# A change to a kernel

A Trainium2 kernel in raw Bass. Each change is traced through the code before it is run; then its result is given, and at the end why.

## The inputs

The reference program's inputs, by name, type and shape:

~~~text
L0_attn_x: float32 [16, 512, 256]
L0_attn_wq: float32 [256, 256]
L0_attn_bq: float32 [256]
L0_attn_wk: float32 [256, 256]
L0_attn_bk: float32 [256]
L0_attn_wv: float32 [256, 256]
L0_attn_bv: float32 [256]
L0_attn_wbeta: float32 [256, 16]
L0_attn_bbeta: float32 [16]
L0_attn_wo: float32 [256, 256]
L0_attn_bo: float32 [256]
L0_attn_w1: float32 [256, 1024]
L0_attn_b1: float32 [1024]
L0_attn_w2: float32 [1024, 256]
L0_attn_b2: float32 [256]
L0_attn_ln1_scale: float32 [256]
L0_attn_ln2_scale: float32 [256]
L0_ffn_weight: float32 [256, 256]
L0_ffn_disha: float32 [64, 256]
~~~

## The kernel

This version passes the check below. Parts that the changes do not touch are left out, as marked.

~~~python
from contextlib import ExitStack
import concourse.bass as bass
from concourse import mybir
F32 = mybir.dt.float32
F16 = mybir.dt.float16
ALU = mybir.AluOpType
ACT = mybir.ActivationFunctionType
P = 128
B, S, D, H, FF = 16, 512, 256, 16, 1024
E = D // H
C = 32
CHUNKS = S // C
G4 = 4
BG = B // G4
KT = D // P
MT = FF // P
# ... lines 17 to 22 left out
RH = G4 // 2
HN = RH * P
# ... lines 25 to 27 left out
class Rota:
    def __init__(self, banks, filled, act_read, dve_read, phases, done):
        self.banks, self.sems = banks, (filled, act_read, dve_read)
# ... lines 31 to 33 left out
        for ph, fills in phases.items():
            counts = [[0, 0, 0] for _ in banks]
            for i, (name, kind) in enumerate(fills):
# ... lines 37 to 39 left out
                counts[b][1] += "A" in kind
# ... lines 41 to 43 left out
    def bank(self, name):
        return self.banks[self.at[name][1]]
    def count(self, name, which, p):
        ph, b, before, _, _ = self.at[name]
# ... lines 48 to 51 left out
    def on_free(self, name, p):
        _, b, _, last, _ = self.at[name]
        which = 1 if last[-1] == "A" else 2
        return self.sems[which][b], self.count(name, which, p)
    def on_filled(self, name, p):
        return self.sems[0][self.at[name][1]], self.count(name, 0, p) + 1
# ... lines 58 to 61 left out
    def filled(self, name):
        return self.sems[0][self.at[name][1]]
# ... lines 64 to 73 left out
def gated_delta_block(nc, A):
    x, out = A["L0_attn_x"], A["out"]
    ctx = ExitStack()
    with ctx:
# ... lines 78 to 92 left out
        b1_cols = sb("b1_cols", [P, MT])
        bias_in = sb("bias_in", [1, 2, D])
        bias_rows = sb("bias_rows", [1, 2, 2, D], F16)
        ones_row = sb("ones_row", [1, P], F16)
        wqkv = sb("wqkv", [P, 2, 3, KT, D], F16)
        wbeta = sb("wbeta", [P, 2, KT, P], F16)
        wo = sb("wo", [P, 2, KT, D], F16)
        w1 = sb("w1", [P, 2, KT, FF], F16)
        w2 = sb("w2", [P, 2, MT, D], F16)
        wffn = sb("wffn", [P, 2, KT, D], F16)
        xa = sb("xa", [P, G4, D])
# ... lines 104 to 121 left out
        regI = sb("regI", [P, 4 * part])
# ... lines 123 to 144 left out
        xd = sb("xd", [P, G4, D])
        rsd, nmr = sb("rsd", [P, 2, G4]), sb("nmr", [P, 2, G4])
        x1 = sb("x1", [P, G4, D])
# ... lines 148 to 150 left out
        gg = sb("gg", [P, 2, MT, HN], F16)
# ... lines 152 to 162 left out
        inv_ready = sem("inv_ready")
# ... lines 164 to 166 left out
        u_filled, uh_ready, ublk_ready = sem("u_filled"), sem("uh_ready"), sem("ublk_ready")
        ds_done, o_filled, oh_ready, o_ready = sem("ds_done"), sem("o_filled"), sem("oh_ready"), sem("o_ready")
        xd_loaded, lnx_ready, ssq_ready = sem("xd_loaded"), sem("lnx_ready"), sem("ssq_ready")
        sdr_ready, hs1_ready = sem("sdr_ready"), sem("hs1_ready")
        gl_ready, y_stats, sdy_ready = sem("gl_ready"), sem("y_stats"), sem("sdy_ready")
        hs2_ready, out_stored, xd_free = sem("hs2_ready"), sem("out_stored"), sem("xd_free")
        dve_step, pool_step = sem("dve_step"), sem("pool_step")
        pe_passed = sem("pe_passed")
        own, pown = Steps(), Steps()
        a_fills = [("hT0", "AV"), ("hT1", "AV"), ("k0", "A"), ("k1", "A"), ("q0", "AV"), ("q1", "AV"),
                   ("ks0", "A"), ("ks1", "A"), ("v0", "A"), ("v1", "A"), ("beta", "A"), ("kr0", "V"), ("kr1", "V")]
# ... lines 178 to 186 stand in the diff
                                 for w in ("_filled", "_act_read", "_dve_read")], phases, done)
        def floor0(v):
            return max(v, 0) if type(v) is int else v
        def before_cd(ph, c):
            if ph == "T":
                return [("D1", c), ("T", c), ("D2", floor0(c - 1))]
            t = c + (1 if ph == "D1" else 2)
            return [("D1", c + (ph == "D2")), ("T", min(t, CHUNKS) if type(t) is int else t), ("D2", c)]
        ra = rota("a", [ps[4], ps[5]], {"A": a_fills}, lambda ph, c: [("A", c)])
        rd = rota("d", [ps[6], ps[7]], {"D1": d1_fills, "T": t_fills, "D2": d2_fills}, before_cd)
        def tokens(ap, c, b):
            return ap.rearrange("(r b) t d -> b t r d", b=BG)[b, bass.ds(c * C, C), :, :]
        def mm3(out_, lh, rh, first, last=True, skip=False):
            passes = ((0, 0), (0, 1), (1, 0))
            for n, (a, b) in enumerate(passes):
                ins = nc.tensor.matmul(out_, lh(a), rh(b), start=first and n == 0,
                                       stop=last and n == 2, skip_group_check=skip)
            return ins
# ... lines 205 to 208 left out
        def sp_load_a(sp, c, first=False):
            if not first:
                sp.wait_ge(*ra.on_filled("hT1", c - 1))
# ... lines 212 to 223 left out
        def pe_turn(pe, a):
            for h in range(2):
                n = f"hT{h}"
                pe.wait_ge(hs_ready, a * G4 + (h + 1) * RH)
                pe.wait_ge(*ra.on_free(n, a))
                for r in range(RH):
                    for t in range(KT):
                        s = (r * KT + t) * P
                        ins = nc.tensor.transpose(ra.bank(n)[:, s:s + P],
                                                  xa[:, h * RH + r, t * P:(t + 1) * P], ident[:, :])
                ins.then_inc(ra.filled(n), 1)
        def pe_project(pe, a, w):
# ... lines 236 to 239 left out
            for g in range(KT):
                n = f"{w}{g}"
                pe.wait_ge(*ra.on_free(n, a))
                for t in range(KT):
                    ins = mm3(ra.bank(n)[:, :], lambda z: wqkv[:, z, wi, t, g * P:(g + 1) * P],
                              lambda z: hf[:, z, t, :], t == 0, t == KT - 1)
                ins.then_inc(ra.filled(n), 1)
        def pe_beta(pe, a):
            pe.wait_ge(*ra.on_free("beta", a))
            for t in range(KT):
                ins = mm3(ra.bank("beta")[:, :], lambda z: wbeta[:, z, t, :], lambda z: hf[:, z, t, :],
                          t == 0, t == KT - 1)
            ins.then_inc(ra.filled("beta"), 1)
        def pe_norms(pe, a):
            for g in range(KT):
                n = f"ks{g}"
                pe.wait_ge(*ra.on_act(f"k{g}", a))
                pe.wait_ge(*ra.on_free(n, a))
# ... lines 258 to 260 left out
                ins.then_inc(ra.filled(n), 1)
        def pe_norms_back(pe, a):
            for g in range(KT):
                n = f"kr{g}"
                pe.wait_ge(rn_ready, a * KT + g + 1)
                pe.wait_ge(*ra.on_free(n, a))
# ... lines 267 to 269 left out
                ins.then_inc(ra.filled(n), 1)
        def pe_gram(pe, a, r):
            pe.wait_ge(kblk_ready, a * G4 + r + 1)
            for g in range(KT):
                n = f"G{r}{g}"
                pe.wait_ge(*ra.on_free(n, a))
                for b in range(BG):
                    u = g * BG + b
                    ins = mm3(ra.bank(n)[:, b * P:(b + 1) * P],
                              lambda z: kblk[:, z, u, :, :].rearrange("p q t -> p (q t)"),
                              lambda z: kqm[:, z, u, :, :, :].rearrange("p h a t -> p (h a t)"), True)
                ins.then_inc(ra.filled(n), 1)
        def pe_lanes(pe, a):
            pe.wait_ge(*ra.on_act(f"G{G4 - 1}{KT - 1}", a))
            pe.wait_ge(*ra.on_act(f"G{G4 - 1}{KT - 2}", a))
            for i8 in range(4):
                n = f"LA{i8}"
                pe.wait_ge(*ra.on_free(n, a))
                pe.sem_inc(pe_passed, 1)
                for i in range(8):
                    for s in reversed(range(SEL)):
                        hp = slice(s * LN, (s + 1) * LN)
                        ins = turn64(ra.bank(n)[:, i * R64:(i + 1) * R64], gram[hp, :, i8 * 8 + i], hp)
                ins.then_inc(ra.filled(n), 1)
            pe.wait_ge(beta_ready, a + 1)
            pe.wait_ge(*ra.on_free("LB", a))
            pe.sem_inc(pe_passed, 1)
            for s in reversed(range(SEL)):
                hp = slice(s * LN, (s + 1) * LN)
                ins = turn64(ra.bank("LB")[:, 0:R64], beta_j[hp, :], hp)
            ins.then_inc(ra.filled("LB"), 1)
        def pe_t(pe, c):
            pe.wait_ge(inv_ready, c + 1)
            for i8 in range(4):
                n = f"TF{i8}"
                pe.wait_ge(*rd.on_free(n, c))
# ... lines 306 to 311 left out
                ins.then_inc(rd.filled(n), 1)
        def pe_ksqs(pe, c, k, r):
            pe.wait_ge(sblk_ready, c * G4 + r + 1)
            pe.wait_ge(o_ready, floor0(c * G4 + r - 1))
            for b in range(BG):
                for g in range(KT):
                    u = b * KT + g
                    t0 = (r * BG + b) * C
                    ins = mm3(xbank[r % 2][:, u * 2 * C:(u + 1) * 2 * C], lambda z: sblk[:, z, u, :],
                              lambda z: kq[:, z, k, :, g, t0:t0 + C], u == 0, u == BG * KT - 1, True)
            ins.then_inc(ksqs_done, 1)
        def pe_u(pe, c, r):
# ... lines 324 to 327 left out
            for b in range(BG):
                for g in range(KT):
                    for hh in range(HH):
                        u = (b * KT + g) * HH + hh
                        ins = mm3(ubank[:, u * E:(u + 1) * E],
# ... lines 333 to 335 left out
        def pe_s_and_o(pe, c, k, r):
            pe.wait_ge(ublk_ready, c * G4 + r + 1)
            pe.wait_ge(p_ready, c * G4 + r + 1)
            for b in range(BG):
                for g in range(KT):
                    for hh in range(HH):
                        u = (b * KT + g) * HH + hh
                        s = ((r * BG + b) * KT + g) * E
                        ins = mm3(state[:, s:s + E], lambda z: kjb[:, hh, z, g * BG + b, :],
                                  lambda z: uc[:, r % 2, z, u * E:(u + 1) * E], False, True, True)
            ins.then_inc(ds_done, 1)
            for b in range(BG):
                for g in range(KT):
                    for hh in range(HH):
                        s = (b * KT + g) * 2 * C + C
                        ins = mm3(xbank[r % 2][:, s:s + C], lambda z: ub[:, hh, z, b * KT + g, :],
                                  lambda z: pt[:, z, k, g, r * BG + b, hh, :], False, True, True)
            ins.then_inc(o_filled, 1)
        def add_row(out_, which):
            nc.tensor.matmul(out_, ones_row[:, :], bias_rows[:, 0, which, :], start=True, stop=False)
            nc.tensor.matmul(out_, ones_row[:, :], bias_rows[:, 1, which, :], start=False, stop=False)
        def pe_out_proj(pe, d):
            for h in range(2):
                n = f"x1{h}"
                pe.wait_ge(o_ready, d * G4 + (h + 1) * RH)
                pe.wait_ge(*rd.on_free(n, d))
                for r in range(RH):
                    add_row(rd.bank(n)[:, r * D:(r + 1) * D], 0)
                    for t in range(KT):
                        ins = mm3(rd.bank(n)[:, r * D:(r + 1) * D], lambda z: of[:, z, h * RH + r, t, :],
                                  lambda z: wo[:, z, t, :], False, t == KT - 1)
                ins.then_inc(rd.filled(n), 1)
        def pe_turn_d(pe, d, tag, ready):
            for h in range(2):
                n = f"{tag}{h}"
                pe.wait_ge(ready, d * G4 + (h + 1) * RH)
                pe.wait_ge(*rd.on_free(n, d))
                for r in range(RH):
                    for t in range(KT):
                        s = (r * KT + t) * P
# ... lines 376 to 384 stand in the diff
                    m = m2 * 2 + j
                    for t in range(KT):
# ... lines 387 to 402 stand in the diff
                pe.wait_ge(*rd.on_dve(f"h2{h}", d))
                pe.wait_ge(*rd.on_free(n, d))
                for r in range(RH):
                    s = (h * RH + r) * P
                    for t in range(KT):
                        ins = mm3(rd.bank(n)[:, r * D:(r + 1) * D], lambda z: hd[:, z, t, s:s + P],
                                  lambda z: wffn[:, z, t, :], t == 0, t == KT - 1)
                ins.then_inc(rd.filled(n), 1)
        def pe_chunk(pe, c, k, t=True, a=True, d=True):
            if a:
                pe_project(pe, c + 1, "k")
                pe_project(pe, c + 1, "q")
            if d:
                pe_out_proj(pe, c - 1)
            if a:
                pe_norms(pe, c + 1)
                pe_project(pe, c + 1, "v")
                pe_beta(pe, c + 1)
            if d:
# ... lines 422 to 454 stand in the diff
                pe_turn_d(pe, c - 1, "h2", hs2_ready)
            pe_u(pe, c, 3)
            if t:
                pe_turn(pe, c + 2)
            if d:
                pe_ffn(pe, c - 1)
            pe_s_and_o(pe, c, k, 3)
        def row_halves(bank):
            return bank[:, :].rearrange("p (r t n) -> p t r n", r=RH, t=KT)
        def col_halves(tile, z, h):
            return tile[:, z, :, h * HN:(h + 1) * HN].rearrange("p t (r n) -> p t r n", r=RH)
# ... lines 466 to 471 left out
        def act_turned(act, a):
            for h in range(2):
                n = f"hT{h}"
                act.wait_ge(*ra.on_filled(n, a))
                nc.scalar.activation(col_halves(hf, 0, h), row_halves(ra.bank(n)),
                                     ACT.Copy).then_inc(ra.act_read(n), 1)
        def act_keys(act, a):
            act.wait_ge(kn_split, a)
            for g in range(KT):
                n = f"k{g}"
                bias = qkv_bias[:, 0, g:g + 1]
                act.wait_ge(*ra.on_filled(n, a))
# ... lines 484 to 486 left out
        def act_queries(act, a, k):
            for g in range(KT):
                n = f"q{g}"
                act.wait_ge(*ra.on_filled(n, a))
                nc.scalar.activation(kq[:, 0, k, 1, g, :], ra.bank(n)[:, :], ACT.Identity,
                                     bias=qkv_bias[:, 1, g:g + 1]).then_inc(ra.act_read(n), 1)
        def act_norms(act, a):
            for g in range(KT):
                n = f"ks{g}"
                act.wait_ge(*ra.on_filled(n, a))
                nc.scalar.activation(sdk[:, g, :], ra.bank(n)[:, 0:G4 * 8], ACT.Sqrt).then_inc(ra.act_read(n), 1)
        def act_values(act, a, k):
            for g in range(KT):
                n = f"v{g}"
                act.wait_ge(*ra.on_filled(n, a))
                nc.scalar.activation(vf[:, k, g, :], ra.bank(n)[:, :], ACT.Identity,
                                     bias=qkv_bias[:, 2, g:g + 1]).then_inc(ra.act_read(n), 1)
        def act_beta(act, a):
            act.wait_ge(*ra.on_filled("beta", a))
            act.wait_ge(beta_ready, a)
            nc.scalar.activation(beta_f[:, :], ra.bank("beta")[:, :], ACT.Tanh, bias=beta_bias[:, 0:1],
                                 scale=0.5).then_inc(ra.act_read("beta"), 1)
        def act_keys_high(act, a, k):
# ... lines 510 to 516 stand in the diff
                src = ra.bank(n)[:, :].rearrange("p (b h s) -> p b h s", b=BG, h=HH)[:, :, :, 0:C]
# ... lines 518 to 523 stand in the diff
        def p_part(z, k, r):
            return pt[:, z, k, :, r * BG:(r + 1) * BG, :, :].rearrange("p g b h i -> p g (b h) i")
        def act_lanes(act, a):
            for i8 in range(4):
                n = f"LA{i8}"
                act.wait_ge(*ra.on_filled(n, a))
                nc.scalar.activation(al[:, i8 * 8:i8 * 8 + 8, :, :].rearrange("p i q j -> p (i q j)"),
                                     ra.bank(n)[:, :], ACT.Copy).then_inc(ra.act_read(n), 1)
            act.wait_ge(*ra.on_filled("LB", a))
            nc.scalar.activation(bl[:, :, :].rearrange("p q j -> p (q j)"), ra.bank("LB")[:, 0:R64],
                                 ACT.Copy).then_inc(ra.act_read("LB"), 1)
        def act_state(act, c):
            act.wait_ge(ds_done, c * G4)
            nc.scalar.activation(st[:, 0, :], state[:, :], ACT.Copy).then_inc(sh_ready, 1)
        def act_t(act, c):
            for i8 in range(4):
                n = f"TF{i8}"
                act.wait_ge(*rd.on_filled(n, c))
# ... lines 542 to 544 left out
        def act_t_blocks(act, c, r):
            act.wait_ge(u_filled, c * G4 + r)
            if r == 0:
                act.wait_ge(*rd.on_act("TF3", c))
# ... lines 549 to 558 left out
        def act_o(act, c, r, d):
            act.wait_ge(o_filled, c * G4 + r + 1)
            if d:
                act.wait_ge(*rd.on_filled(f"x1{r // RH}", c - 1))
# ... lines 563 to 571 left out
        def act_squares(act, d):
            for r in range(G4):
                act.wait_ge(*rd.on_dve(f"x1{r // RH}", d))
                nc.scalar.activation(ge[:, r // 2, r % 2, :], x1[:, r, :], ACT.Square,
                                     accum_out=ssq[:, r:r + 1]).then_inc(ssq_ready, 1)
            act.wait_ge(ssq_ready, (d + 1) * G4)
            nc.scalar.activation(sdr[:, :], ssq[:, :], ACT.Sqrt, bias=eps_rms[:, 0:1],
                                 scale=1.0 / D).then_inc(sdr_ready, 1)
        def act_turned_d(act, d, tag):
            for h in range(2):
                n = f"{tag}{h}"
# ... lines 583 to 590 stand in the diff
                    act.wait_ge(gl_ready, d * MT + h * 4 + m2 - 1)
                for j in range(2):
                    m = m2 * 2 + j
                    nc.scalar.activation(ge[:, m2 % 2, j, :], rd.bank(n)[:, j * HN:(j + 1) * HN],
                                         ACT.Gelu_apprx_tanh, bias=b1_cols[:, m:m + 1])
                    ins = nc.scalar.activation(gg[:, 0, m, :], rd.bank(n)[:, j * HN:(j + 1) * HN],
                                               ACT.Gelu_apprx_tanh, bias=b1_cols[:, m:m + 1])
                ins.then_inc(rd.act_read(n), 1)
        def act_norm_y(act, d):
            act.wait_ge(y_stats, d + 1)
            nc.scalar.activation(sdy[:, :], mv2[:, :, 1], ACT.Sqrt, bias=eps_ln[:, 0:1]).then_inc(sdy_ready, 1)
        def act_chunk(act, c, k, t=True, a=True, d=True):
            act_state(act, c)
            if a:
                act_keys(act, c + 1)
                act_queries(act, c + 1, 1 - k)
                act_norms(act, c + 1)
            if d:
                act_layer_norm(act, c - 1, 1 - k)
                act_squares(act, c - 1)
            if a:
                act_values(act, c + 1, 1 - k)
                act_beta(act, c + 1)
            if d:
# ... lines 615 to 644 stand in the diff
                act_norm1(act, c + 2)
            if d:
                act_norm_y(act, c - 1)
            if t:
                act_norm2(act, c + 2)
            act_o(act, c, 2, d)
            act_r(act, c, 3)
            if d:
                act_turned_d(act, c - 1, "h2")
            act_u(act, c, 3)
            if t:
                act_turned(act, c + 2)
            act_o(act, c, 3, d)
        V = nc.vector
# ... lines 659 to 720 left out
        def dve_keys(dve, a):
            for g in range(KT):
                n = f"kr{g}"
                dve.wait_ge(*ra.on_filled(n, a))
# ... lines 725 to 730 left out
        def dve_key_blocks(dve, a, k, r, first=False):
            if not (first and r == 0):
                dve.wait_ge(*ra.on_filled(f"G{(r - 1) % G4}1", a if r else a - 1))
            for z in range(2):
                src = kq[:, z, k, :, :, r * P:(r + 1) * P].rearrange("p w g (b t) -> p w g b t", b=BG)
                for hh in range(HH):
                    V.tensor_scalar(kqm[:, z, :, hh, :, :].rearrange("p (g b) w t -> p w g b t", g=KT), src,
                                    par_col[:, hh:hh + 1], None, ALU.mult)
            src = kq[:, :, k, 0, :, r * P:(r + 1) * P].rearrange("p z g (b t) -> p z g b t", b=BG)
            for q in range(Q4):
                ins = V.tensor_scalar(kblk[:, :, :, q, :].rearrange("p z (g b) t -> p z g b t", g=KT), src,
                                      quad_col[:, q:q + 1], None, ALU.mult)
            ins.then_inc(kblk_ready, 1)
        def dve_p_mask(dve, a, r):
            dve.wait_ge(p_ready, a * G4 + r)
            for g in range(KT):
                n = f"G{r}{g}"
                dve.wait_ge(*ra.on_act(n, a))
                src = ra.bank(n)[:, :].rearrange("p (u s) -> p u s", s=2 * C)[:, :, C:2 * C]
                V.tensor_tensor(ptmp[:, g, :, :], src, causal[:, :].unsqueeze(1).to_broadcast([P, BG * HH, C]),
                                ALU.mult).then_inc(ra.dve_read(n), 1)
        def dve_p_low(dve, a, k, r):
            dve.wait_ge(phi_ready, a * G4 + r + 1)
            V.tensor_tensor(p_part(1, k, r), ptmp[:, :, :, :], p_part(0, k, r), ALU.subtract).then_inc(p_ready, 1)
# ... lines 755 to 767 left out
        def dve_t(dve, c):
# ... lines 769 to 775 left out
            dve.wait_ge(*rd.on_dve("TF2", c))
            dve.wait_ge(*rd.on_dve("TF3", c))
# ... lines 778 to 821 left out
        def dve_x1(dve, d):
            dve.wait_ge(lnx_ready, d + 1)
            for h in range(2):
                n = f"x1{h}"
                dve.wait_ge(*rd.on_filled(n, d))
                rs = slice(h * RH, (h + 1) * RH)
                V.tensor_tensor(x1[:, rs, :], rd.bank(n)[:, :].rearrange("p (r d) -> p r d", r=RH), x1[:, rs, :],
                                ALU.add).then_inc(rd.dve_read(n), 1)
        def dve_rms(dve, d):
            dve.wait_ge(sdr_ready, d + 1)
            V.reciprocal(rdr[:, :], sdr[:, :]).then_inc(dve_step, own.one())
            V.tensor_tensor(xd[:, :, :], xd[:, :, :], x1[:, :, :], ALU.add).then_inc(dve_step, own.one())
            dve.wait_ge(dve_step, own.n)
            for r in range(G4):
                V.tensor_scalar(x1[:, r, :], x1[:, r, :], rdr[:, r:r + 1], None, ALU.mult).then_inc(hs1_ready, 1)
        def dve_turned_d(dve, d, tag):
            for h in range(2):
                n = f"{tag}{h}"
# ... lines 840 to 847 stand in the diff
                                ALU.subtract).then_inc(gl_ready, 1)
        def dve_y(dve, d, h):
            n = f"w2{h}"
            dve.wait_ge(*rd.on_filled(n, d))
            rs = slice(h * RH, (h + 1) * RH)
            V.tensor_tensor(xd[:, rs, :], rd.bank(n)[:, :].rearrange("p (r d) -> p r d", r=RH), xd[:, rs, :],
                            ALU.add).then_inc(rd.dve_read(n), 1)
            dve.wait_ge(*rd.on_dve(n, d))
            for r in range(h * RH, (h + 1) * RH):
                V.bn_stats(bn6d[:, r, :], xd[:, r, :]).then_inc(dve_step, own.one())
# ... lines 858 to 869 left out
        def dve_out(dve, d):
            for h in range(2):
                n = f"ff{h}"
                dve.wait_ge(*rd.on_filled(n, d))
                rs = slice(h * RH, (h + 1) * RH)
                V.tensor_tensor(xd[:, rs, :], rd.bank(n)[:, :].rearrange("p (r d) -> p r d", r=RH), xd[:, rs, :],
                                ALU.add).then_inc(rd.dve_read(n), 1)
        def dve_a(dve, a, k, first=False):
# ... lines 878 to 887 left out
            for r in range(G4):
                dve_key_blocks(dve, a, k, r, first)
                dve_p_mask(dve, a, r)
                dve_p_low(dve, a, k, r)
        def dve_chunk(dve, c, k, t=True, a=True, d=True):
# ... lines 893 to 902 left out
                if d:
                    dve.wait_ge(lnx_ready, l + 1)
                dve_keep_norm(dve, 1 - k)
            if d:
                dve_rms(dve, l)
            if a:
                dve_keys(dve, n)
                dve_beta(dve, n)
            if d:
                dve_turned_d(dve, l, "h1")
# ... lines 913 to 953 stand in the diff
            dve_r_low(dve, c, 2)
# ... lines 955 to 962 stand in the diff
                dve_y(dve, l, 1)
                dve_y_stats(dve, l)
            if t:
                dve_norm2(dve, c + 2)
            dve_kj(dve, c, k, 3)
            if d:
                dve_y_norm(dve, l)
            if t:
                dve_norm3(dve, c + 2)
            dve_o(dve, c, 2)
            dve_r(dve, c, k, 3)
            dve_r_low(dve, c, 3)
            if d:
                dve_turned_d(dve, l, "h2")
            dve_u(dve, c, 3)
            if t:
                dve_turned(dve, c + 2)
            if d:
                dve_out(dve, l)
            dve_o(dve, c, 3)
        def pool_inverse(pool, a):
            g = nc.gpsimd
            pool.wait_ge(*ra.on_act("LA3", a))
            pool.wait_ge(*ra.on_act("LA2", a))
            pool.wait_ge(*ra.on_act("LB", a))
            beta_i = bl[:, :, :].rearrange("p q i -> p i q")
            g.tensor_tensor(al[:, :, :, :], al[:, :, :, :], beta_i.unsqueeze(3).to_broadcast([P, C, Q2, C]),
                            ALU.mult).then_inc(pool_step, pown.one())
            g.memset(tl[:, :, :, :].rearrange("p i q m -> p (i q m)"), 0.0).then_inc(pool_step, pown.one())
            pool.wait_ge(pool_step, pown.n)
            tflat = tl[:, :, :, :].rearrange("p i q m -> p (i q m)")
            for q in range(Q2):
                diag = tflat[:, q * C:q * C + (C - 1) * (Q2 * C + 1) + 1:Q2 * C + 1]
                ins = g.tensor_copy(diag, bl[:, q, :])
            ins.then_inc(pool_step, pown.one())
            pool.wait_ge(pool_step, pown.n)
            for j in range(C - 1):
                rows, cols = C - 1 - j, j + 1
                tmp = prod[:, 0:rows * Q2 * cols].rearrange("p (i q m) -> p i q m", i=rows, q=Q2)
                shape = [P, rows, Q2, cols]
                g.tensor_tensor(tmp, al[:, j + 1:C, :, j:j + 1].to_broadcast(shape),
                                tl[:, j:j + 1, :, 0:cols].to_broadcast(shape), ALU.mult).then_inc(pool_step, pown.one())
                pool.wait_ge(pool_step, pown.n)
                dst = tl[:, j + 1:C, :, 0:cols]
                last = g.tensor_tensor(dst, dst, tmp, ALU.subtract)
                if j == C - 2:
                    last.then_inc(inv_ready, 1)
                else:
                    last.then_inc(pool_step, pown.one())
                    pool.wait_ge(pool_step, pown.n)
        stage_a, stage_t = regI[:, 0:2 * part], regI[:, 2 * part:4 * part]
        w1_in = stage_a[:, 0:KT * FF].rearrange("p (t n) -> p t n", t=KT)
        w2_in = stage_a[:, KT * FF:KT * FF + MT * D].rearrange("p (t n) -> p t n", t=MT)
        sq_in = stage_t[:, 0:6 * KT * D].rearrange("p (w t n) -> p w t n", w=6, t=KT)
        dish = stage_t[:, 3072:3072 + D]
# ... lines 1018 to 1021 left out
        loads = [(w1_in, rows(A["L0_attn_w1"])), (w2_in, rows(A["L0_attn_w2"])),
                 (sq_in[:, 0], rows(A["L0_attn_wk"])), (sq_in[:, 1], rows(A["L0_attn_wq"])),
                 (sq_in[:, 2], rows(A["L0_attn_wv"])), (sq_in[:, 3], rows(A["L0_attn_wo"])),
                 (sq_in[:, 4], rows(A["L0_ffn_weight"])), (wb_in, rows(A["L0_attn_wbeta"])),
                 (dish[0:R64, :], A["L0_ffn_disha"]), (dish[R64:P, :], A["L0_ffn_disha"]),
                 (ln_cols[:, 0, :], A["L0_attn_ln1_scale"].rearrange("(t p) -> p t", p=P)),
                 (ln_cols[:, 1, :], A["L0_attn_ln2_scale"].rearrange("(t p) -> p t", p=P)),
                 (b1_cols[:, :], A["L0_attn_b1"].rearrange("(t p) -> p t", p=P)),
                 (bias_in[:, 0, :], A["L0_attn_bo"].rearrange("(a n) -> a n", a=1)),
                 (bias_in[:, 1, :], A["L0_attn_b2"].rearrange("(a n) -> a n", a=1))]
        for i, w in enumerate(("bk", "bq", "bv")):
            loads.append((qkv_bias[:, i, :], A[f"L0_attn_{w}"].rearrange("(t p) -> p t", p=P)))
        bb = A["L0_attn_bbeta"].rearrange("(g q h a) -> g q h a", g=KT, q=Q4, a=1)
# ... lines 1035 to 1057 left out
        def _(pool):
# ... lines 1059 to 1090 left out
            g.tensor_tensor(par_col[:, :], head_col[:, 0, :], head_col[:, 1, :], ALU.add).then_inc(pool_step, pown.one())
            for q in range(2, Q4):
                pool.wait_ge(pool_step, pown.n)
                g.tensor_tensor(par_col[:, :], par_col[:, :], head_col[:, q, :],
                                ALU.add).then_inc(pool_step, pown.one())
            hb = hc.unsqueeze(2).to_broadcast([P, 8, E])
            g.tensor_copy(head_mask[:, :, :], hb)
            g.tensor_copy(quad_mask[:, :, :], quad_col[:, :].unsqueeze(2).to_broadcast([P, Q4, E])
                          ).then_inc(setup_pool, 1)
            pool.wait_ge(setup_act, 1)
            pool.wait_ge(setup_dve, 3)
            pool.wait_ge(pool_step, pown.n)
            pool.sem_clear(pool_step)
            pown.n = 0
            pool_inverse(pool, 0)
            pool_inverse(pool, 1)
            pool.wait_ge(pool_step, pown.n)
            pool.sem_clear(pool_step)
            pown.n = 0
            with pool.Fori(1, CHUNKS // 2) as p:
                pool_inverse(pool, p * 2)
                pool_inverse(pool, p * 2 + 1)
                pool.wait_ge(pool_step, pown.n)
                pool.sem_clear(pool_step)
                pown.n = 0
        @block.scalar
        def _(act):
            act.wait_ge(setup_dve, 2)
# ... lines 1119 to 1122 left out
            nc.scalar.activation(bias_rows[:, 0, :, :], bias_in[:, :, :], ACT.Copy)
            nc.scalar.activation(wbeta[:, 0, :, :], wb_pad, ACT.Copy)
            nc.scalar.activation(w1[:, 0, :, :], w1_in, ACT.Copy)
            nc.scalar.activation(w2[:, 0, :, :], w2_in, ACT.Copy).then_inc(setup_act, 1)
            act_norm1(act, 0)
            act_norm2(act, 0)
            act_turned(act, 0)
            act_keys(act, 0)
            act_queries(act, 0, 0)
            act_norms(act, 0)
            act_values(act, 0, 0)
# ... lines 1134 to 1140 stand in the diff
            act_turned(act, 1)
            act_chunk(act, 0, 0, d=False)
            with act.Fori(1, CHUNKS // 2 - 1) as p:
                act_chunk(act, p * 2 - 1, 1)
                act_chunk(act, p * 2, 0)
            act_chunk(act, CHUNKS - 3, 1)
            act_chunk(act, CHUNKS - 2, 0, t=False)
            act_chunk(act, CHUNKS - 1, 1, t=False, a=False)
            last = CHUNKS - 1
# ... lines 1150 to 1157 stand in the diff
        def _(pe):
            pe.wait_ge(setup_pool, 2)
            pe.wait_ge(w_loaded, 16 * (len(loads) + len(late)))
            nc.tensor.matmul(state[:, :], kjb[:, 0, 0, 0, :], kjb[:, 0, 0, 0:4, :].rearrange("p u n -> p (u n)"),
                             start=True, stop=True)
            for t in range(KT):
                for o in range(KT):
                    ins = nc.tensor.transpose(ps[4][:, (t * KT + o) * P:(t * KT + o + 1) * P],
                                              sq_in[:, 4, o, t * P:(t + 1) * P], ident[:, :])
            ins.then_inc(setup_pe, 1)
            pe.wait_ge(setup_dve, 3)
# ... lines 1169 to 1175 left out
            for r in range(G4):
                pe_gram(pe, 0, r)
            pe_lanes(pe, 0)
            pe_turn(pe, 1)
            pe_chunk(pe, 0, 0, d=False)
            with pe.Fori(1, CHUNKS // 2 - 1) as p:
                pe_chunk(pe, p * 2 - 1, 1)
                pe_chunk(pe, p * 2, 0)
            pe_chunk(pe, CHUNKS - 3, 1)
            pe_chunk(pe, CHUNKS - 2, 0, t=False)
            pe_chunk(pe, CHUNKS - 1, 1, t=False, a=False)
            last = CHUNKS - 1
# ... lines 1188 to 1195 stand in the diff
        def _(dve):
            dve.wait_ge(w_loaded, 16 * (len(loads) + len(late)))
            dve.wait_ge(setup_pool, 2)
            V.tensor_scalar(beta_bias[:, :], beta_bias[:, :], 0.5, None, ALU.mult)
            V.memset(wb_pad.rearrange("p t h -> p (t h)"), 0.0).then_inc(dve_step, own.one())
            n = own.n
            dve.wait_ge(dve_step, n)
            for t in range(KT):
                for w in range(3):
                    V.tensor_scalar(sq_in[:, w, t, :], sq_in[:, w, t, :], ln_cols[:, 0, t:t + 1], None, ALU.mult)
                V.tensor_scalar(w1_in[:, t, :], w1_in[:, t, :], ln_cols[:, 1, t:t + 1], None, ALU.mult)
# ... lines 1207 to 1212 left out
            for t in range(KT):
                ins = V.tensor_tensor(sq_in[:, 5, t, :], ps[4][:, t * D:(t + 1) * D], dish, ALU.add)
# ... lines 1215 to 1223 left out
            V.tensor_tensor(w2[:, 1, :, :], w2_in, w2[:, 0, :, :], ALU.subtract).then_inc(setup_dve, 1)
# ... lines 1225 to 1233 left out
            with dve.Fori(1, CHUNKS // 2 - 1) as p:
                dve_chunk(dve, p * 2 - 1, 1)
                dve_chunk(dve, p * 2, 0)
                dve.wait_ge(dve_step, own.n)
                dve.sem_clear(dve_step)
                own.n = 0
            dve_chunk(dve, CHUNKS - 3, 1)
            dve_chunk(dve, CHUNKS - 2, 0, t=False)
            dve_chunk(dve, CHUNKS - 1, 1, t=False, a=False)
            last = CHUNKS - 1
# ... lines 1244 to 1252 stand in the diff
            dve_turned_d(dve, last, "h2")
            dve_out(dve, last)
_INS = ['L0_attn_x', 'L0_attn_wq', 'L0_attn_bq', 'L0_attn_wk', 'L0_attn_bk', 'L0_attn_wv', 'L0_attn_bv',
        'L0_attn_wbeta', 'L0_attn_bbeta', 'L0_attn_wo', 'L0_attn_bo', 'L0_attn_w1', 'L0_attn_b1', 'L0_attn_w2',
        'L0_attn_b2', 'L0_attn_ln1_scale', 'L0_attn_ln2_scale', 'L0_ffn_weight', 'L0_ffn_disha']
def kernel(**inputs):
    import numpy as _np
    import concourse.bacc as _bacc
    from concourse import mybir as _mybir
    from concourse.bass_utils import run_bass_kernel_spmd as _run
# ... lines 1263 to 1272 left out
~~~

## The check

Each version is built for the chip and then run in the instruction-level simulator with its race detector on. The run must end, and the outputs must be finite and agree with the reference within bounds. A version can fail by a data race, a semaphore race, a deadlock, NaN or inf, wrong values, a read of memory that it has not written, or a refusal by the build. The simulator fills memory that was never written with NaN and refuses most reads of bytes that still belong to an earlier tile.

## Change 1, to the kernel above

~~~diff
--- before.py
+++ after.py
@@ -178,9 +178,8 @@
         a_fills += [(f"G{r}{g}", "AV") for r in range(G4) for g in range(KT)]
         a_fills += [(f"LA{i}", "A") for i in range(4)] + [("LB", "A")]
         d1_fills = [("x10", "V"), ("x11", "V"), ("h10", "AV"), ("h11", "AV")] + [(f"w10{m}", "A") for m in range(4)]
-        d1_fills += [("w20", "V")]
         t_fills = [(f"TF{i}", "AV") for i in range(4)]
-        d2_fills = [(f"w11{m}", "A") for m in range(4)] + [("w21", "V"), ("h20", "AV"), ("h21", "AV"),
+        d2_fills = [("w20", "V")] + [(f"w11{m}", "A") for m in range(4)] + [("w21", "V"), ("h20", "AV"), ("h21", "AV"),
                                                            ("ff0", "V"), ("ff1", "V")]
         def rota(tag, banks, phases, done):
             return Rota(banks, *[[sem(f"{tag}{w}{i}") for i in range(len(banks))]
@@ -376,9 +375,9 @@
                         ins = nc.tensor.transpose(rd.bank(n)[:, s:s + P], x1[:, h * RH + r, t * P:(t + 1) * P],
                                                   ident[:, :])
                 ins.then_inc(rd.filled(n), 1)
-        def pe_w1(pe, d, h):
+        def pe_w1(pe, d, h, fills):
             pe.wait_ge(*rd.on_dve(f"h1{h}", d))
-            for m2 in range(4):
+            for m2 in fills:
                 n = f"w1{h}{m2}"
                 pe.wait_ge(*rd.on_free(n, d))
                 for j in range(2):
@@ -387,16 +386,17 @@
                         ins = mm3(rd.bank(n)[:, j * HN:(j + 1) * HN], lambda z: w1[:, z, t, m * P:(m + 1) * P],
                                   lambda z: hd[:, z, t, h * HN:(h + 1) * HN], t == 0, t == KT - 1)
                 ins.then_inc(rd.filled(n), 1)
-        def pe_w2(pe, d, h):
+        def pe_w2(pe, d, h, r):
             n = f"w2{h}"
-            pe.wait_ge(*rd.on_free(n, d))
-            pe.wait_ge(gl_ready, d * MT + (h + 1) * 4)
-            for r in range(RH):
-                add_row(rd.bank(n)[:, r * D:(r + 1) * D], 1)
-                for m in range(MT):
-                    ins = mm3(rd.bank(n)[:, r * D:(r + 1) * D], lambda z: gg[:, z, m, r * P:(r + 1) * P],
-                              lambda z: w2[:, z, m, :], False, m == MT - 1)
-            ins.then_inc(rd.filled(n), 1)
+            if r == 0:
+                pe.wait_ge(*rd.on_free(n, d))
+                pe.wait_ge(gl_ready, d * MT + (h + 1) * 4)
+            add_row(rd.bank(n)[:, r * D:(r + 1) * D], 1)
+            for m in range(MT):
+                ins = mm3(rd.bank(n)[:, r * D:(r + 1) * D], lambda z: gg[:, z, m, r * P:(r + 1) * P],
+                          lambda z: w2[:, z, m, :], False, m == MT - 1)
+            if r == RH - 1:
+                ins.then_inc(rd.filled(n), 1)
         def pe_ffn(pe, d):
             for h in range(2):
                 n = f"ff{h}"
@@ -422,33 +422,34 @@
                 pe_turn_d(pe, c - 1, "h1", hs1_ready)
             if a:
                 pe_norms_back(pe, c + 1)
-            if d:
-                pe_w1(pe, c - 1, 0)
+            for r in range(G4):
+                if a:
+                    pe_gram(pe, c + 1, r)
+                if d:
+                    pe_w1(pe, c - 1, 0, [r])
             if a:
-                pe_gram(pe, c + 1, 0)
-            if d:
-                pe_w2(pe, c - 1, 0)
-            if a:
-                pe_gram(pe, c + 1, 1)
+                pe_lanes(pe, c + 1)
             pe_t(pe, c)
             pe_ksqs(pe, c, k, 0)
-            if a:
-                pe_gram(pe, c + 1, 2)
+            if d:
+                pe_w2(pe, c - 1, 0, 0)
             pe_u(pe, c, 0)
-            if a:
-                pe_gram(pe, c + 1, 3)
+            if d:
+                pe_w2(pe, c - 1, 0, 1)
             pe_s_and_o(pe, c, k, 0)
             pe_ksqs(pe, c, k, 1)
-            if a:
-                pe_lanes(pe, c + 1)
+            if d:
+                pe_w1(pe, c - 1, 1, [0, 1])
             pe_u(pe, c, 1)
+            if d:
+                pe_w1(pe, c - 1, 1, [2, 3])
             pe_s_and_o(pe, c, k, 1)
             pe_ksqs(pe, c, k, 2)
             if d:
-                pe_w1(pe, c - 1, 1)
+                pe_w2(pe, c - 1, 1, 0)
             pe_u(pe, c, 2)
             if d:
-                pe_w2(pe, c - 1, 1)
+                pe_w2(pe, c - 1, 1, 1)
             pe_s_and_o(pe, c, k, 2)
             pe_ksqs(pe, c, k, 3)
             if d:
@@ -510,7 +511,7 @@
             for g in range(KT):
                 act.wait_ge(*ra.on_dve(f"kr{g}", a))
                 nc.scalar.activation(kq[:, 0, k, 0, g, :], kraw[:, g, :], ACT.Copy).then_inc(knhi_ready, 1)
-        def act_gram(act, a, k, r):
+        def act_gram(act, a, r):
             for g in range(KT):
                 n = f"G{r}{g}"
                 act.wait_ge(*ra.on_filled(n, a))
@@ -518,6 +519,7 @@
                 dst = gram.rearrange("p (b g h) i -> p b g h i", b=B, g=KT)
                 nc.scalar.activation(dst[:, r * BG:(r + 1) * BG, g, :, :], src,
                                      ACT.Copy).then_inc(ra.act_read(n), 1)
+        def act_p_high(act, a, k, r):
             act.wait_ge(*ra.on_dve(f"G{r}0", a))
             act.wait_ge(*ra.on_dve(f"G{r}1", a))
             nc.scalar.activation(p_part(0, k, r), ptmp[:, :, :, :], ACT.Copy).then_inc(phi_ready, 1)
@@ -583,8 +585,8 @@
                 act.wait_ge(*rd.on_filled(n, d))
                 nc.scalar.activation(col_halves(hd, 0, h), row_halves(rd.bank(n)),
                                      ACT.Copy).then_inc(rd.act_read(n), 1)
-        def act_gelu(act, d, h):
-            for m2 in range(4):
+        def act_gelu(act, d, h, fills):
+            for m2 in fills:
                 n = f"w1{h}{m2}"
                 act.wait_ge(*rd.on_filled(n, d))
                 if h or m2 >= 2:
@@ -615,30 +617,30 @@
                 act_turned_d(act, c - 1, "h1")
             if a:
                 act_keys_high(act, c + 1, 1 - k)
-            if d:
-                act_gelu(act, c - 1, 0)
+            for r in range(G4):
+                if a:
+                    act_gram(act, c + 1, r)
+                if d:
+                    act_gelu(act, c - 1, 0, [r])
+                if a:
+                    act_p_high(act, c + 1, 1 - k, r)
             if a:
-                act_gram(act, c + 1, 1 - k, 0)
-                act_gram(act, c + 1, 1 - k, 1)
+                act_lanes(act, c + 1)
             act_t(act, c)
             act_t_blocks(act, c, 0)
             act_r(act, c, 0)
-            if a:
-                act_gram(act, c + 1, 1 - k, 2)
             act_u(act, c, 0)
-            if a:
-                act_gram(act, c + 1, 1 - k, 3)
             act_t_blocks(act, c, 1)
             act_o(act, c, 0, d)
             act_r(act, c, 1)
-            if a:
-                act_lanes(act, c + 1)
+            if d:
+                act_gelu(act, c - 1, 1, [0, 1])
             act_u(act, c, 1)
             act_t_blocks(act, c, 2)
+            if d:
+                act_gelu(act, c - 1, 1, [2, 3])
             act_o(act, c, 1, d)
             act_r(act, c, 2)
-            if d:
-                act_gelu(act, c - 1, 1)
             act_u(act, c, 2)
             act_t_blocks(act, c, 3)
             if t:
@@ -840,8 +842,8 @@
                 dve.wait_ge(*rd.on_act(n, d))
                 V.tensor_tensor(col_halves(hd, 1, h), row_halves(rd.bank(n)), col_halves(hd, 0, h),
                                 ALU.subtract).then_inc(rd.dve_read(n), 1)
-        def dve_gelu(dve, d, h):
-            for m2 in range(4):
+        def dve_gelu(dve, d, h, fills):
+            for m2 in fills:
                 dve.wait_ge(*rd.on_act(f"w1{h}{m2}", d))
                 ms2 = slice(m2 * 2, m2 * 2 + 2)
                 V.tensor_tensor(gg[:, 1, ms2, :], ge[:, m2 % 2, :, :], gg[:, 0, ms2, :],
@@ -913,41 +915,35 @@
             if a:
                 dve_keys_low(dve, n, 1 - k)
                 dve_key_blocks(dve, n, 1 - k, 0)
-            if d:
-                dve_gelu(dve, l, 0)
-            if a:
-                dve_key_blocks(dve, n, 1 - k, 1)
-                dve_p_mask(dve, n, 0)
-            if d:
-                dve_y(dve, l, 0)
-            if a:
-                dve_p_low(dve, n, 1 - k, 0)
-                dve_key_blocks(dve, n, 1 - k, 2)
-                dve_p_mask(dve, n, 1)
+            for r in range(G4):
+                if a:
+                    if r + 1 < G4:
+                        dve_key_blocks(dve, n, 1 - k, r + 1)
+                    dve_p_mask(dve, n, r)
+                if d:
+                    dve_gelu(dve, l, 0, [r])
+                if a:
+                    dve_p_low(dve, n, 1 - k, r)
             dve_t(dve, c)
             dve_t_blocks(dve, c, 0)
             dve_r(dve, c, k, 0)
-            if a:
-                dve_p_low(dve, n, 1 - k, 1)
             dve_r_low(dve, c, 0)
-            if a:
-                dve_key_blocks(dve, n, 1 - k, 3)
-                dve_p_mask(dve, n, 2)
             dve_s_blocks(dve, c, 1)
             dve_u(dve, c, 0)
-            if a:
-                dve_p_low(dve, n, 1 - k, 2)
-                dve_p_mask(dve, n, 3)
             dve_t_blocks(dve, c, 1)
+            if d:
+                dve_y(dve, l, 0)
             dve_kj(dve, c, k, 1)
             dve_o(dve, c, 0)
             dve_r(dve, c, k, 1)
-            if a:
-                dve_p_low(dve, n, 1 - k, 3)
             dve_r_low(dve, c, 1)
             dve_s_blocks(dve, c, 2)
+            if d:
+                dve_gelu(dve, l, 1, [0, 1])
             dve_u(dve, c, 1)
             dve_t_blocks(dve, c, 2)
+            if d:
+                dve_gelu(dve, l, 1, [2, 3])
             dve_kj(dve, c, k, 2)
             dve_o(dve, c, 1)
             dve_r(dve, c, k, 2)
@@ -955,8 +951,6 @@
             dve_s_blocks(dve, c, 3)
             if t:
                 dve_norm1(dve, c + 2)
-            if d:
-                dve_gelu(dve, l, 1)
             dve_u(dve, c, 2)
             dve_t_blocks(dve, c, 3)
             if d:
@@ -1134,7 +1128,8 @@
             act_beta(act, 0)
             act_keys_high(act, 0, 0)
             for r in range(G4):
-                act_gram(act, 0, 0, r)
+                act_gram(act, 0, r)
+                act_p_high(act, 0, 0, r)
             act_lanes(act, 0)
             act_norm1(act, 1)
             act_norm2(act, 1)
@@ -1150,8 +1145,8 @@
             act_layer_norm(act, last, 1)
             act_squares(act, last)
             act_turned_d(act, last, "h1")
-            act_gelu(act, last, 0)
-            act_gelu(act, last, 1)
+            act_gelu(act, last, 0, range(4))
+            act_gelu(act, last, 1, range(4))
             act_norm_y(act, last)
             act_turned_d(act, last, "h2")
         @block.tensor
@@ -1188,8 +1183,9 @@
             pe_out_proj(pe, last)
             pe_turn_d(pe, last, "h1", hs1_ready)
             for h in range(2):
-                pe_w1(pe, last, h)
-                pe_w2(pe, last, h)
+                pe_w1(pe, last, h, range(4))
+                pe_w2(pe, last, h, 0)
+                pe_w2(pe, last, h, 1)
             pe_turn_d(pe, last, "h2", hs2_ready)
             pe_ffn(pe, last)
         @block.vector
@@ -1244,9 +1240,9 @@
             dve_x1(dve, last)
             dve_rms(dve, last)
             dve_turned_d(dve, last, "h1")
-            dve_gelu(dve, last, 0)
+            dve_gelu(dve, last, 0, range(4))
             dve_y(dve, last, 0)
-            dve_gelu(dve, last, 1)
+            dve_gelu(dve, last, 1, range(4))
             dve_y(dve, last, 1)
             dve_y_stats(dve, last)
             dve_y_norm(dve, last)
~~~

### Trace

1. The hunks in order.
 - Rota "d": `("w20", "V")` moves from the end of `d1_fills` to the front of `d2_fills`. This touches ps[6], ps[7] and their counts.
 - `pe_w1` takes a list of fills, and `pe_w2` takes one `r`. Bank `w2h`, `gg` and `gl_ready` are touched.
 - `pe_chunk`: the four `pe_gram` calls, `pe_w1(.., 0, [r])` and `pe_lanes(pe, c + 1)` now all stand before `pe_t(pe, c)`. The w2 and second-half w1 work spreads over the recurrence steps.
 - `act_gram` is split into `act_gram` and `act_p_high`, and `act_gelu` takes a list.
 - `act_chunk`: gram, gelu, p_high and `act_lanes(act, c + 1)` now stand before `act_t(act, c)`.
 - `dve_gelu` takes a list, and `dve_chunk` is reordered to match.
 - The prologue and tail calls are adapted.

2. Rota "d". D1 now has 8 fills, T has 4 and D2 has 10. The bank rule stands in left-out lines; if it is index modulo two, w20 follows TF2 on one bank and w110 follows TF3 on the other. PE order in a chunk is x1, h1, w10m, TF, w20, w11m, w21, h2, ff. That is D1, T, D2, as `before_cd` counts it. In the tail no T stands between D1(15) and D2(15). Could w20 then overwrite w102 before ACT has read it, since its `on_free` follows a "V" kind? `pe.wait_ge(gl_ready, d * MT + (h + 1) * 4)` asks 15*8+4 = 124, which needs all four w10 subtracts. Each of those follows `dve.wait_ge(*rd.on_act(f"w1{h}{m2}", d))`. The bank is free.

3. Splitting `pe_w2`. r = 0 writes columns 0..255 and ends with stop at m = 7. r = 1 opens with `add_row(..., start=True)`. By the Trainium skill's PSUM page, a start clears the bank's written bits but not the data, and the r = 0 group is already complete. Between the halves stands `pe_u`, which writes `ubank`. The single `then_inc` sits on the last matmul of r = 1, so the filled count stays one per fill.

4. Does the earlier gelu of half 1 overwrite `gg` while w20 reads it? `pe_w1(pe, c - 1, 1, [0, 1])` follows both halves of w20 on PE. The skill's TensorE page states that matmuls complete in program order. ACT waits on the fill of w110 before writing `gg[:, 0, m, :]`, and DVE waits on ACT. The w20 reads are over by then. The `ge` slot reuse needs d*8 + h*4 + m2 - 1, which counts the subtract two fills earlier, so it holds for the sliced calls too.

5. Can the new loop over r deadlock? Take r = 0. PE fills G00 and G01, then w100. DVE passes `dve_key_blocks(.., 1)` on G01 filled, and `dve_p_mask(0)` waits for ACT's copies. ACT does gram 0, gelu 0, then `act_p_high`, which waits for that mask. DVE's gelu 0 waits for ACT's gelu, and p_low waits for phi. PE's gram 1 needs kblk and mask 0, both already on their way. r = 1 and 2 repeat this, and ACT's gelu at m2 = 2 asks d*8+1, met by DVE's gelu 0. At r = 3 no key block follows. `pe_lanes` then needs ACT's G30 and G31, mask 3 and `beta_ready`; `dve_beta` stands earlier on DVE. No cycle shows.

6. `act_lanes` writes `al` and `bl`, neither of which has a chunk index: `al[:, i8 * 8:i8 * 8 + 8, :, :]`. Their reader is `pool_inverse(pool, a)`. It multiplies `al` in place, then for j = 0..30 reads `al[:, j + 1:C, :, j:j + 1]`, and it reads `bl` for the diagonal. What orders the rewrite for chunk c+1 after inverse c?

 Before the change, `act_lanes(c + 1)` followed `act_t(c)`. That waits on `rd.on_filled("TFn", c)`, PE fills TF only after `pe.wait_ge(inv_ready, c + 1)`, and `inv_ready` comes from the last instruction of inverse c. That chain was the order.

7. After the change both `pe_lanes(pe, c + 1)` and `act_lanes(act, c + 1)` stand before `pe_t(pe, c)` and `act_t(act, c)`. Take c = 0. The prologue runs `act_lanes(0)`, and Pool starts inverse 0 once LA2, LA3 and LB are read. ACT goes on with norm 1, keys, queries, gram 0..3 of chunk 1, then `act_lanes(1)`. Its waits are `ra.on_filled("LA0", 1)` and so on. PE's LA fills wait for ACT's G30 and G31 and for `ra.on_free`, whose counters are ACT and DVE reads, and the LB fill also for `beta_ready`. None of these is incremented by Pool.

 Does earlier chunk-0 work imply inverse 0 complete? `act_state` asks `ds_done` >= 0, and no d work exists at c = 0. The gram path runs from x and the weights alone. `pe.sem_inc(pe_passed, 1)` is an increment, and neither `act_lanes` nor `pool_inverse`, both printed in full, waits on it. So ACT's writes of `al` and `bl` for chunk 1 are unordered against Pool's reads for chunk 0.

8. In a middle chunk, c = 5, the state comes from chunk 4, which needed inverse 4 only. `inv_ready` >= 6 is asked at `pe_t(pe, 5)`, after the lanes of chunk 6. The same gap stands. At c = 15, `a=False` and no lanes run.

9. A second overlap follows on `tl`. Inverse c+1 starts with `g.memset(tl...)` after waiting only for LA3, LA2 and LB of c+1. Those reads used to come after the TF fills of c. Now `pe_t(c)` comes later on PE, and its consumers are not waited for by Pool. The exact source operand of `pe_t` is in left-out lines 306 to 311, so this one stays probable. The fault on `al` does not need it.

10. The remaining places. `gram` is rewritten by ACT for a+1 after G fills that follow `pe_lanes(a)` on PE, so it stays ordered. `ptmp` is guarded by `p_ready` and `phi_ready`. `pt` is indexed by `1 - k`, so the earlier p_low touches the other half from the chunk in use.

11. Weighing. The rota move, the w2 split and the gelu slices hold, and no wait cycle appears. The lanes moved ahead of the only wait tying ACT to Pool's inverse, so `al` and `bl` are rewritten with nothing ordering them after Pool's reads. This is met in the first chunk on any schedule as a missing order, and wrong values would only follow from it. The forecast is a data race on `al`, between ACT's copy and Pool's multiply.

Verdict before the run: it fails with a data race (chance of passing: 4 in 100).

### Result

The version failed with a data race.

~~~text
RaceCondition: Single-core race (core 0)
WRITE(regI) without proper synchronization with prior op READ(regI) which is Pool instruction #34, but this WRITE is only synchronized with Pool instructions through #29.
Prior Instruction I-364 :  PL TensorTensor wait:S[pool_step]>=3 out=[dt.float32@prod_set:[[512, 128], [1, 62]]] in=[dt.float32@regI_set+64:[[8192, 128], [32, 62]], dt.float32@regI_set+2048:[[8192, 128], [0, 31], [32, 2]]] op=AluOpType.mult  update:S[pool_step]++1
Current Instruction I-1059 : ACT Activation wait:S[a_filled1]>=24 out=[dt.float32@regI_set:[[8192, 128], [1, 512]]] in=[dt.float32@ps5_set:[[512, 128], [1, 512]], 0, 1, 0] func=ActivationFunctionType.Copy  update:S[a_act_read1]++1
~~~

## Trying a fix

Steps 6 and 7 found this fault. I-1059 is ACT's chunk-1 copy of LA0 into `al` at `regI` offset 0; I-364, Pool #34, is inverse 0's j = 0 multiply reading `al` at +64, while ACT is ordered only through #29. Lanes directly behind the T step restore order for `al`, `bl` and `tl`.

~~~diff
--- before.py
+++ after.py
@@ -428,7 +428,7 @@
                 if d:
                     pe_w1(pe, c - 1, 0, [r])
+            pe_t(pe, c)
             if a:
                 pe_lanes(pe, c + 1)
-            pe_t(pe, c)
             pe_ksqs(pe, c, k, 0)
             if d:
@@ -625,7 +625,7 @@
                 if a:
                     act_p_high(act, c + 1, 1 - k, r)
+            act_t(act, c)
             if a:
                 act_lanes(act, c + 1)
-            act_t(act, c)
             act_t_blocks(act, c, 0)
             act_r(act, c, 0)
~~~

`act_t(c)` waits for the TF fills, which follow `inv_ready` >= c + 1 on PE, so the lane copies come after inverse c and after PE's TF work. Both rotas keep their fill order, so no count changes. `dve_t` needs nothing from the lanes, so no wait cycle appears. What remains is a second fault in the reordered w2 and gelu work or in left-out lines; the printed waits cover those, and passing is likely. Chance of passing: 88 in 100.

The patched version passed the check.

The run confirms that the lanes placed directly behind the T step pass; the patched version was not run on a chip. The patch cures the fault. It gives up PE's early lane transposes, which write only PSUM and now also wait for inverse c. No run tested the two moves apart or showed the `tl` overlap. The output offset 0 with 512 elements makes the copy LA0; that it is of chunk 1 rests on the left-out bank rule, and "`dve_t` needs nothing from the lanes" partly on left-out lines 769 to 775.

## Why change 1 failed

A write to SBUF needs a wait chain from the earlier readers on another engine; the rule comes from the code and the message. Before the change, ACT's wait on the TF fills, which follow PE's `pe.wait_ge(inv_ready, c + 1)`, gave `al` that chain. A chip would be exposed too: the Trainium skill's architecture page says engines run in parallel and synchronise only by semaphores.

The trace in hindsight. The forecast before the first run was right, and by the real cause; steps 6 and 7 decided it. One detail in step 9 is false: an inverse does not start with the `tl` memset, which stands second, after the multiply of `al`; the forecast does not rest on it. The recount agrees: 8, 4 and 10 fills in step 2, 15*8+4 = 124, j = 0..30, and `inv_ready` >= 6 at c = 5.

The bank rule in step 2 rested on left-out lines; bank `ps5` and the count of 24 fit the alternation for rota "a", since 13 fills of chunk 0, 10 before LA0 and LA0 itself make 24. Step 9, on `tl`, rested on the left-out source operand of `pe_t`. The failing run stopped earlier, so no run showed that overlap. The patched version orders the memset: Pool waits for ACT's lane reads, and `act_lanes(act, c + 1)` now follows ACT's waits on the TF fills of chunk c.

To carry over. When a block that rewrites a single-buffered tile is moved ahead of another wait on its queue, check whether that wait was the only thing ordering the rewrite after the tile's readers on a different engine.
